# A change to a kernel

A Trainium2 kernel in raw Bass. Each change is traced through the code before it is run; then its result is given, and at the end why.

## The inputs

From the reference program:

~~~python
kernel_name = 'mk_conv_seq_d1_conv_nchw256_r4_8aa79f'
~~~

The reference program's inputs, by name, type and shape:

~~~text
x: float32 [16, 64, 16, 16]
L0_conv_norm1_g: float32 [64]
L0_conv_norm1_b: float32 [64]
L0_conv_in_w: float32 [192, 64]
L0_conv_in_b: float32 [192]
L0_conv_out_w: float32 [64, 64]
L0_conv_out_b: float32 [64]
L0_conv_proj_w: float32 [64, 64]
L0_conv_proj_b: float32 [64]
L0_conv_norm2_g: float32 [64]
L0_conv_norm2_b: float32 [64]
L0_conv_fc1_w: float32 [256, 64]
L0_conv_fc1_b: float32 [256]
L0_conv_fc2_w: float32 [64, 256]
L0_conv_fc2_b: float32 [64]
~~~

## The kernel

This version passes the check below. Parts that the changes do not touch are left out, as marked.

~~~python
from contextlib import ExitStack
import numpy as np
import concourse.bass as bass
from concourse import mybir
F32 = mybir.dt.float32
BF16 = mybir.dt.bfloat16
ALU = mybir.AluOpType
ACT = mybir.ActivationFunctionType
AX = mybir.AxisListType
B, C, HH, WW = 16, 64, 16, 16
WIN, SHIFT = 8, 4
HEADS = 8
D = C // HEADS
HIDDEN = 4 * C
EPS = 1e-6
P = 128
TOK = HH * WW
TILES = B // 2
L = WIN * WIN
BLK = TOK // P
GRP = BLK * 2
SLOTS = 4
RG = SLOTS * D
M2 = HIDDEN // P
STEP = 2 * TOK
STEPS = TILES // 2
ALL = TILES * TOK
QB = 4
VB = 5
AHEAD = 3
NV = 10
B1, BQK, QS, BV, OUTB, PROJB, B2, FC2B, FC1B = 0, 1, 2, 3, 4, 5, 6, 7, 8
E_VEC = 0
E_SEL = E_VEC + NV
E_SPREAD = E_SEL + 6
E_ONES = E_SPREAD + 24
E_SLOT = E_ONES + 32
E_ROW = E_SLOT + SLOTS
E_G1 = E_ROW + 2
E_IN = E_G1 + 2
EARLY = E_IN + 3 * C
LATE = HIDDEN + M2 * C + 2 * P + C
def swin_block_kernel(nc, x_tok_d, x_ch_d, early_d, ident_d, late_d, out_d):
    ctx = ExitStack()
    with ctx:
        def sb(name, shape, dtype=F32):
            return ctx.enter_context(nc.sbuf_tensor(name, shape, dtype))
        def bank(name, n=1):
            return ctx.enter_context(nc.psum_tensor(name, [P, n, 512], F32))
        def sem(name):
            return ctx.enter_context(nc.semaphore(name))
# ... lines 52 to 82 left out
        minus_sel = sb("minus_sel", [P, 6, L], BF16)
        zeros = sb("zeros", [P, P])
        stats1 = sb("stats1", [P, 2, GRP, 6])
        mv1 = sb("mv1", [P, 2, GRP, 2])
# ... lines 87 to 92 left out
        masked = sb("masked", [P, QB, SLOTS, 2, TOK])
        vz = sb("vz", [P, VB, 2, BLK, HEADS, 4 * D])
        row_max = sb("row_max", [P, 2, 32])
        max_t = sb("max_t", [P, 2, 32])
        max_x = sb("max_x", [P, 2, 2, 2 * TOK], BF16)
        probs = sb("probs", [P, 2, 1024])
        sums = sb("sums", [P, 16, 32])
        recip = sb("recip", [P, 16, 2])
        attn_tok = sb("attn_tok", [P, 16, 16])
        attn = sb("attn", [P, TOK])
        y_both = sb("y_both", [P, 2, ALL])
        y_all = y_both[:, 0, :]
        y_sq = y_both[:, 1, :]
        y_part = sb("y_part", [P, TOK])
        y_mean = sb("y_mean", [P, L])
        y_msq = sb("y_msq", [P, L])
        y_var_row = sb("y_var_row", [P, L])
        y_var = sb("y_var", [P, BLK, 32])
        rstd2 = sb("rstd2", [P, BLK, 2])
        rstd2_x = sb("rstd2_x", [P, 2, BLK, P])
        z_all = sb("z_all", [P, ALL])
        hidden = sb("hidden", [P, 2, M2, 2, STEP])
        result = sb("result", [P, 2, STEP])
        ps_s = bank("ps_s", 2)
        ps_t = bank("ps_t", 2)
        ps_m = bank("ps_m", 2)
        ps_u = bank("ps_u")
        ps_o = bank("ps_o")
        early_loaded = sem("early_loaded")
        ident_loaded = sem("ident_loaded")
        late_loaded = sem("late_loaded")
        xch_loaded = sem("xch_loaded")
        zeros_set = sem("zeros_set")
        half_set = sem("half_set")
        mean_w_set = sem("mean_w_set")
        masked_zeroed = [sem(f"masked_zeroed{i}") for i in range(QB)]
        vz_zeroed = sem("vz_zeroed")
        vz_zeroed_act = sem("vz_zeroed_act")
        vz_zeroed_dve = sem("vz_zeroed_dve")
        vz_set = sem("vz_set")
        bias_product_done = sem("bias_product_done")
        b_qk_made = sem("b_qk_made")
        w_in_scaled = sem("w_in_scaled")
        w_in_mean_done = sem("w_in_mean_done")
        w_qkv_made = sem("w_qkv_made")
        minus_sel_made = sem("minus_sel_made")
        late_products_done = sem("late_products_done")
        late_weights_made = sem("late_weights_made")
        w_fc1_scaled = sem("w_fc1_scaled")
        w_fc1_mean_done = sem("w_fc1_mean_done")
        w_fc1_made = sem("w_fc1_made")
        x_stats_done = sem("x_stats_done")
        x_moments_done = sem("x_moments_done")
        x_var_done = sem("x_var_done")
        x_rstd_done = sem("x_rstd_done")
        x_scaled = sem("x_scaled")
        x_first_var_done = sem("x_first_var_done")
        x_first_scaled = sem("x_first_scaled")
        x_transposed = sem("x_transposed")
        xn_copied = sem("xn_copied")
        qk_projected = sem("qk_projected")
        v_projected = sem("v_projected")
        qk_first_copied = sem("qk_first_copied")
        qk_copied = sem("qk_copied")
        v_copied = sem("v_copied")
        k_masked_dve = sem("k_masked_dve")
        k_masked_act = sem("k_masked_act")
        q_masked_act = sem("q_masked_act")
        k_masked = [sem(f"k_masked{i}") for i in range(QB)]
        q_masked = [sem(f"q_masked{i}") for i in range(QB)]
        scores_done = sem("scores_done")
        max_found = sem("max_found")
# ... lines 165 to 193 left out
        XTOK = [(0, 1), (1, 2), (2, 4), (4, 8)]
        def bf16_high(ap):
            return ap.bitcast(BF16).rearrange("q (i b) -> q i b", b=2)[:, :, 1]
        def xtok_load(k):
            return next(i for i, (a, b) in enumerate(XTOK) if a <= k < b)
        def tile_ok(k):
            return 0 <= k < TILES
        def tokens(k):
            return slice(k * TOK, (k + 1) * TOK)
        def qb(k):
            return (k + 1) % QB
        PAIRED = (3, 5)
        def score_bank(k, w):
            return ps_t if k == 0 and w == 1 else ps_s
        def scores_t_bank(k, w):
            return ps_m if k >= TILES - 3 and w == 1 else ps_t
        SPLIT = (TILES - 5, TILES - 4)
        def store_parts(s):
            return [(0, STEP // 2), (STEP // 2, STEP)] if s == STEPS - 1 else [(0, STEP)]
        def spread_bank(k):
            if k < TILES - 4:
                return ps_m[:, 1, :]
            return (ps_u[:, 0, 0:], ps_u[:, 0, TOK:], ps_o[:, 0, 0:], ps_o[:, 0, TOK:])[k - TILES + 4]
        def fc1_bank(s, m):
            return (ps_s, ps_t, ps_m)[(2 * s + m) % 3]
        def fc2_bank(s, a=0):
            return ps_o if s == 2 else ps_m if a else ps_u
        block = ctx.enter_context(nc.Block())
        @block.sync
        def _(sp):
            def mask_heads(k, dst, src, done, heads=SLOTS, tiles=1):
                b, last = qb(k), k + tiles - 1
                sp.wait_ge(qk_copied, last + 1)
                if k < QB:
                    sp.wait_ge(masked_zeroed[k], 1)
                if last >= QB:
                    sp.wait_ge(scores_shifted, 2 * (last - QB) + 2)
                for h in range(heads):
                    sp.dma_start(masked[dst + h:dst + C:SLOTS, b:b + tiles, h],
                                 qk[src + h:src + C:SLOTS, b:b + tiles]).then_inc(done, 16)
# ... lines 234 to 236 left out
            for k in range(1, TILES):
                mask_heads(k, 0, C, k_masked[k % QB], 2 if k in (1, 2) else SLOTS)
                if k - 1 in PAIRED:
                    mask_heads(k - 1, C, 0, q_masked[(k - 1) % QB], tiles=2)
                elif k not in PAIRED:
                    mask_heads(k, C, 0, q_masked[k % QB])
            for s in range(STEPS):
# ... lines 244 to 249 left out
        def _(pe):
            def warm_up(products, ps=ps_t):
                for _ in range(products):
                    nc.tensor.matmul(ps[:, 0, 0:P], zeros[:], zeros[:], start=True, stop=True)
            def x_transpose(k):
                if k == 0:
                    pe.wait_ge(x_first_scaled, 1)
                    pe.wait_ge(ident_loaded, 16)
                else:
                    pe.wait_ge(x_scaled, k)
                if k >= 1:
                    pe.wait_ge(v_copied, 2 * k)
                for n in range(BLK):
                    ins = nc.tensor.transpose(ps_m[:, 0, n * P:(n + 1) * P],
                                              xhat[:, k % 2, n * P:(n + 1) * P], ident)
                ins.then_inc(x_transposed, 1)
            def project_qk(k):
                pe.wait_ge(xn_copied, k + 1)
                if k >= 2 * AHEAD + 1:
                    pe.wait_ge(z_done, k - 2 * AHEAD)
                for w in range(2):
                    r = slice(C * w, C * w + C)
                    for s in range(2):
                        ins = nc.tensor.matmul(ps_m[C * s:C * s + C, w, 0:TOK], w_qkv[r, C * s:C * s + C],
                                               xn[r, k % 2, :], start=True, stop=True, tile_position=(C * w, C * s))
                ins.then_inc(qk_projected, 1)
            def project_v(k):
                if k == 0:
                    pe.wait_ge(qk_copied, 1)
                for n in range(BLK):
                    for w in range(2):
                        r = slice(C * w, C * w + C)
                        for u in range(2):
                            t = slice((2 * n + u) * L, (2 * n + u + 1) * L)
                            ins = nc.tensor.matmul(ps_m[C * u:C * u + C, w, TOK + n * C:TOK + (n + 1) * C],
                                                   xn[r, k % 2, t], w_qkv[r, 2 * C:3 * C],
                                                   start=True, stop=True, tile_position=(C * w, C * u))
                ins.then_inc(v_projected, 1)
            def project_qkv(k):
                project_qk(k)
                project_v(k)
            def score_unit(ps, base, stationary, k, w, n, g, u):
                b = qb(k)
                r = base + RG * g
                t = slice((2 * n + u) * L, (2 * n + u + 1) * L)
                o = L * (u if base else u ^ g)
                return nc.tensor.matmul(ps[o:o + L, g, n * TOK:(n + 1) * TOK], qk[r:r + RG, b, w, t],
                                        masked[r:r + RG, b, :, w, t], start=(n == 0), stop=True,
                                        skip_group_check=True, tile_position=(r, o))
            def scores_ready(k, w):
                if k == 0:
                    pe.wait_ge(k_masked_dve, w + 1)
                    pe.wait_ge(k_masked_act, w + 1)
                elif w == 0:
                    pe.wait_ge(k_masked[k % QB], 64 * (k // QB) + (0, 32, 32, 64)[k % QB])
                if k == 1 and w == 0:
                    pe.wait_ge(k_masked_dve, 3)
                if k == 2 and w == 0:
                    pe.wait_ge(k_masked_act, 3)
                if k >= 1:
                    pe.wait_ge(max_found, 2 * k + w)
            def scores_t_ready(k, w):
                if w == 0:
                    j = k - 1 if k - 1 in PAIRED else k
                    pe.wait_ge(q_masked[j % QB], {0: 32, 5: 128, 7: 128}.get(j, 64))
                if k == 0:
# ... lines 316 to 320 left out
                if scores_t_bank(k, w) is ps_m:
                    pe.wait_ge(z_done, k - 3)
                    if k == TILES - 3:
                        pe.wait_ge(v_copied, 2 * TILES)
                    else:
                        pe.wait_ge(probs_done, 2 * k)
            def scores(k, w):
                scores_ready(k, w)
                for n in range(BLK):
                    for g in range(2):
                        for u in range(2):
                            ins = score_unit(score_bank(k, w), 0, qk, k, w, n, g, u)
                ins.then_inc(scores_done, 1)
# ... lines 334 to 342 left out
                    for g in range(2):
                        for u in range(2):
                            score_unit(scores_t_bank(j, v), C, qk, j, v, n, g, u)
            def scores_t(j, w):
                scores_t_ready(j, w)
                for n in range(BLK):
                    for g in range(2):
                        for u in range(2):
                            score_unit(scores_t_bank(j, w), C, qk, j, w, n, g, u)
            def shift_scores(k, w):
                pe.wait_ge(max_spread, 2 * k + w + 1)
                if k + w == 0:
                    pe.wait_ge(minus_sel_made, 1)
                for e in range(2 if k == 0 else 1):
                    for g in range(2):
                        for u in range(2):
                            r = L * (u ^ g)
                            t = scores_t_bank(k, w)[L * u:L * u + L, g, :]
                            if k == 0:
                                ins = nc.tensor.matmul(t.rearrange("q (c e i) -> q c e i", c=8, e=2)[:, :, e, :],
                                                       minus_sel[r:r + L, 2 * e + g, :],
                                                       max_x[r:r + L, 0, w, 0:TOK].rearrange("q (c i) -> q c i", c=8),
                                                       start=False, stop=True, skip_group_check=True, tile_position=(r, L * u))
                            else:
                                ins = nc.tensor.matmul(t, minus_sel[r:r + L, 4 + g, :], max_x[r:r + L, k % 2, w, :],
                                                       start=False, stop=True, skip_group_check=True, tile_position=(r, L * u))
                ins.then_inc(scores_shifted, 1)
            def weigh_values(k, w):
                pe.wait_ge(probs_done, 2 * k + w + 1)
                if w == 0:
                    pe.wait_ge(v_copied, 2 * k + 2)
                    if k >= 1:
                        pe.wait_ge(sums_transposed, k)
                    if k == 0:
                        pe.wait_ge(vz_set, 2)
                u5 = ps_u[:, 0, :].rearrange("q (w n e g i) -> q w n e g i", w=2, n=BLK, e=2, g=2)
                for g in range(2):
                    for n in range(BLK):
                        for h in range(SLOTS):
                            c = ((g * BLK + n) * SLOTS + h) * L
                            ins = nc.tensor.matmul(u5[32 * h:32 * h + 32, w, n, :, g, :],
                                                   vz[:, k % VB, w, n, SLOTS * g + h, :], probs[:, w, c:c + L],
                                                   start=True, stop=True, tile_position=(0, 32 * h))
                ins.then_inc(values_weighed, 1)
            def project_out(k):
                pe.wait_ge(attn_done, k + 1)
                if k == 0:
                    pe.wait_ge(late_weights_made, 6)
                    pe.wait_ge(w_fc1_made, 1)
                if k >= 1:
                    pe.wait_ge(y_var_row_done, k)
                for j in range(4):
                    u, c = j // 2, 32 * (j % 2)
                    ins = nc.tensor.matmul(ps_o[32 * j:32 * j + 32, 0, 0:TOK], w_out[:, u, c:c + 32], attn[:],
                                           start=True, stop=True, tile_position=(0, 32 * j))
                ins.then_inc(out_projected, 1)
            def y_sum(k):
                pe.wait_ge(y_done, k + 1)
                pe.wait_ge(y_squared, k + 1)
                for j in range(4):
                    c = k * TOK + L * j
                    ins = nc.tensor.matmul(ps_o[32 * j:32 * j + 32, 0, 0:2 * L], ones2, y_both[:, :, c:c + L],
                                           start=True, stop=True, tile_position=(0, 32 * j))
                ins.then_inc(y_summed, 1)
            def y_spread(k):
                pe.wait_ge(y_rstd_wide, k + 1)
                if k < 2:
                    pe.wait_ge(v_copied, 2 * (k + 2 * AHEAD + 1))
                    if k == 1:
                        pe.wait_ge(z_done, 1)
                elif k < TILES - 4:
                    pe.wait_ge(probs_done, 2 * (k + 4))
                elif k == TILES - 4:
                    pe.wait_ge(sums_transposed, TILES)
                elif k == TILES - 2:
                    pe.wait_ge(y_var_done, TILES)
                for n in range(BLK):
# ... lines 420 to 451 left out
            def late_products_out():
                pe.wait_ge(late_loaded, 16)
                pe.wait_ge(b_qk_made, 1)
                nc.tensor.matmul(ps_o[:, 0, 0:C], out_w_x, proj_w_t, start=True, stop=True)
                for w in range(2):
                    nc.tensor.matmul(ps_o[C * w:C * w + C, 0, C:C + 1], proj_w_t, vec[0:C, OUTB:OUTB + 1],
                                     start=True, stop=True)
            def late_products_bias():
                for m in range(M2):
                    nc.tensor.matmul(ps_o[:, 0, C + 1 + m:C + 2 + m], w_fc1_t[0:C, m * P:(m + 1) * P],
                                     vec[0:C, B2:B2 + 1], start=True, stop=True)
                nc.tensor.matmul(ps_o[:, 0, C + 3:C + 4], w_v_x, vec[0:C, B1:B1 + 1],
                                 start=True, stop=True).then_inc(late_products_done, 1)
            def fc1_mean():
                pe.wait_ge(w_fc1_scaled, 1)
                pe.wait_ge(late_weights_made, 5)
                nc.tensor.matmul(ps_o[:, 0, TOK:2 * TOK], mean_w[:], w_fc1_s[:],
                                 start=True, stop=True).then_inc(w_fc1_mean_done, 1)
            def bias_of_v():
                pe.wait_ge(late_weights_made, 5)
                for w in range(2):
                    ins = nc.tensor.matmul(ps_o[C * w:C * w + C, 0, C + 4:C + 5], w_out[:, 0, :], b_v[:],
                                           start=True, stop=True)
                ins.then_inc(late_products_done, 1)
            def first_slot():
                scores_t(0, 0)
                x_transpose(2)
                shift_scores(0, 0)
                project_qkv(2)
                scores_both(1, 0, 0, 1)
                shift_scores(0, 1)
                x_transpose(3)
                weigh_values(0, 0)
                scores(1, 1)
                project_qkv(3)
                late_products_bias()
            def slot(t):
                more = tile_ok(t + 1)
                if more:
                    scores_both(t + 1, 0, t, 0)
                else:
                    scores_t(t, 0)
                if t == 1:
                    x_transpose(AHEAD + 1)
                if t >= TILES - 2:
                    y_spread(t - AHEAD - 1)
                shift_scores(t, 0)
                if t == 1:
                    weigh_values(0, 1)
                if tile_ok(t + AHEAD):
                    project_qkv(t + AHEAD)
                if t >= 2:
                    weigh_values(t - 1, 1)
                    project_out(t - 2)
                if more:
                    scores_both(t + 1, 1, t, 1)
                else:
                    scores_t(t, 1)
                shift_scores(t, 1)
                if t == 1:
                    fc1_mean()
                    bias_of_v()
                if tile_ok(t + AHEAD + 1):
                    x_transpose(t + AHEAD + 1)
                if AHEAD <= t < TILES - 3:
                    y_spread(t - AHEAD)
                weigh_values(t, 0)
                if t >= 2:
                    y_sum(t - 2)
            pe.wait_ge(zeros_set, 1)
            warm_up(8)
            pe.wait_ge(early_loaded, 16)
            nc.tensor.matmul(ps_o[:, 0, 0:1], w_in_t[0:C, 0:2 * C], vec[0:C, B1:B1 + 1],
                             start=True, stop=True).then_inc(bias_product_done, 1)
            warm_up(3)
            pe.wait_ge(mean_w_set, 1)
            pe.wait_ge(w_in_scaled, 1)
            nc.tensor.matmul(ps_u[:, 0, 0:3 * C], mean_w[:], w_scaled[:],
                             start=True, stop=True).then_inc(w_in_mean_done, 1)
            warm_up(1)
            x_transpose(0)
            warm_up(2)
            pe.wait_ge(w_qkv_made, 1)
            project_qk(0)
            late_products_out()
            warm_up(2)
            project_v(0)
            scores(0, 0)
            x_transpose(1)
            scores(0, 1)
            project_qkv(1)
            warm_up(2, ps_u)
            first_slot()
            for t in range(1, TILES):
                slot(t)
            fc1(0, 0)
            fc1(0, 1)
            weigh_values(TILES - 1, 1)
            project_out(TILES - 2)
            fc1(1, 0)
            y_spread(TILES - 4)
            y_spread(TILES - 3)
            y_sum(TILES - 2)
            fc1(1, 1)
            project_out(TILES - 1)
            fc1(2, 0)
            y_sum(TILES - 1)
            fc2(0)
            fc1(2, 1)
            y_spread(TILES - 2)
            y_spread(TILES - 1)
            fc2(1)
            fc1(3, 0)
            fc1(3, 1)
            fc2(2)
            fc2(3)
        @block.vector
        def _(dve):
            def groups(ap):
                return ap.rearrange("q (n c) -> q n c", n=GRP)
            def ln1_stats(k):
                b = k % 2
                dve.wait_ge(xtok_loaded[xtok_load(k)], 16)
                if k >= 3:
                    dve.wait_ge(x_var_done, k - 2)
                for n in range(GRP):
                    c = k * TOK + n * C
                    nc.vector.bn_stats(stats1[:, b, n, :], x_tok[:, c:c + C]).then_inc(x_stats_done, 1)
                dve.wait_ge(x_stats_done, GRP * k + GRP)
                for n in range(GRP):
                    ins = nc.vector.bn_aggr(mv1[:, b, n, :], stats1[:, b, n, :])
                ins.then_inc(x_moments_done, 1)
            def ln1_var_first():
                dve.wait_ge(x_moments_done, 1)
                nc.vector.tensor_scalar(var1[:, 0, :], mv1[:, 0, :, 1], EPS, None, op0=ALU.add).then_inc(x_first_var_done, 1)
            def ln1_scale_first():
                dve.wait_ge(x_rstd_done, 1)
                nc.vector.tensor_tensor(groups(xhat[:, 0, :]), groups(x_tok[:, tokens(0)]),
                                        rstd1[:, 0, :].unsqueeze(2).to_broadcast([P, GRP, C]),
                                        op=ALU.mult).then_inc(x_first_scaled, 1)
            def find_max(k, w):
                dve.wait_ge(scores_done, 2 * k + w + 1)
                if k >= 1:
                    dve.wait_ge(max_transposed, 2 * k + w - 1)
                nc.vector.tensor_reduce(row_max[:, w, 0:16],
                                        score_bank(k, w)[:].rearrange("q g (h j) -> q (g h) j", j=L),
                                        axis=AX.X, op=ALU.max).then_inc(max_found, 1)
            def split_max(k, w):
                dve.wait_ge(max_found, 2 * k + w + 1)
                nc.vector.tensor_tensor(row_max[:, w, 16:32], row_max[:, w, 0:16], bf16_high(row_max[:, w, 0:16]),
                                        op=ALU.subtract).then_inc(max_split, 1)
            def transpose_max(k, w):
                dve.wait_ge(max_split, 2 * k + w + 1)
                if k >= 1:
                    dve.wait_ge(max_spread, 2 * k + w - 1)
                nc.vector.transpose(max_t[:, w, :], row_max[:, w, :]).then_inc(max_transposed, 1)
            def transpose_sums(k):
                dve.wait_ge(values_weighed, 2 * k + 2)
                if k >= 1:
                    dve.wait_ge(attn_scaled, k)
                nc.vector.transpose(sums[:].rearrange("q n r -> q (n r)"), ps_u[:, 0, :]).then_inc(sums_transposed, 1)
            def invert_sums(k):
                dve.wait_ge(sums_transposed, k + 1)
                nc.vector.reciprocal(recip[:], sums[:, :, 2 * D:2 * D + 2]).then_inc(recip_done, 1)
            def scale_attn(k):
                dve.wait_ge(recip_done, k + 1)
                if k >= 1:
                    dve.wait_ge(attn_done, k)
                nc.vector.tensor_tensor(attn_tok[:].rearrange("q n (u d) -> q n u d", u=2),
                                        sums[:, :, 0:2 * D].rearrange("q n (u d) -> q n u d", u=2),
                                        recip[:].unsqueeze(3).to_broadcast([P, 16, 2, D]),
                                        op=ALU.mult).then_inc(attn_scaled, 1)
            def transpose_attn(k):
                dve.wait_ge(attn_scaled, k + 1)
                if k >= 1:
                    dve.wait_ge(out_projected, k)
                nc.vector.transpose(attn[:], attn_tok[:].rearrange("q n e -> q (n e)")).then_inc(attn_done, 1)
            def residual(k):
                dve.wait_ge(out_projected, k + 1)
                if k == 0:
                    dve.wait_ge(xch_loaded, 16)
                    dve.wait_ge(late_weights_made, 6)
                nc.vector.scalar_tensor_tensor(y_all[:, tokens(k)], ps_o[:, 0, 0:TOK], b_out[:, 0:1], x_ch[:, tokens(k)],
                                               op0=ALU.add, op1=ALU.add).then_inc(y_done, 1)
# ... lines 636 to 651 left out
            def ln2_scale(k):
                dve.wait_ge(y_rstd_spread, k + 2 if k in (TILES - 4, TILES - 2) else k + 1)
                nc.vector.tensor_tensor(z_all[:, tokens(k)].rearrange("q (j b i) -> q j b i", j=4, b=BLK),
                                        y_all[:, tokens(k)].rearrange("q (j b i) -> q j b i", j=4, b=BLK),
                                        spread_bank(k)[:, 0:TOK].rearrange("q (b j i) -> q j b i", j=4, b=BLK),
                                        op=ALU.mult).then_inc(z_done, 1)
            def mask_k_first(w):
                if w == 0:
                    dve.wait_ge(qk_first_copied, 1)
                else:
                    dve.wait_ge(qk_copied, 1)
                for h in range(3):
                    ins = nc.vector.tensor_scalar(masked[0:C, qb(0), h, w], qk[C:P, qb(0), w], slot_mask[C:P, h:h + 1], None,
                                                  op0=ALU.mult)
                ins.then_inc(k_masked_dve, 1)
            def late_biases():
                dve.wait_ge(late_weights_made, 2)
                nc.vector.tensor_tensor(b_fc1[:], ps_o[:, 0, C + 1:C + 1 + M2], vec[:, FC1B:FC1B + M2],
                                        op=ALU.add).then_inc(late_weights_made, 1)
                nc.vector.tensor_tensor(b_out[:], ps_o[:, 0, C:C + 1], vec[:, PROJB:PROJB + 1],
                                        op=ALU.add).then_inc(late_weights_made, 1)
                nc.vector.tensor_tensor(b_v[:], ps_o[:, 0, C + 3:C + 4], vec[:, BV:BV + 1],
                                        op=ALU.add).then_inc(late_weights_made, 1)
            def late_bias():
                dve.wait_ge(late_weights_made, 5)
                dve.wait_ge(late_products_done, 2)
                nc.vector.tensor_tensor(b_out[:], b_out[:], ps_o[:, 0, C + 4:C + 5], op=ALU.add).then_inc(late_weights_made, 1)
                dve.wait_ge(w_fc1_mean_done, 1)
                dve.wait_ge(w_fc1_scaled, 1)
                nc.vector.tensor_tensor(w_fc1[:], w_fc1_s[:], ps_o[:, 0, TOK:2 * TOK],
                                        op=ALU.subtract).then_inc(w_fc1_made, 1)
            def spread_max_first(w):
                dve.wait_ge(max_transposed, w + 1)
                nc.vector.tensor_tensor(max_x[:, 0, w, 0:TOK].rearrange("q (c i) -> q c i", c=8),
                                        bf16_high(max_t[:, w, :]).unsqueeze(1).to_broadcast([P, 8, 32]),
                                        spread8.unsqueeze(2).to_broadcast([P, 8, 32]),
                                        op=ALU.mult).then_inc(max_spread, 1)
            def mask_k_half():
                dve.wait_ge(qk_copied, 2)
                dve.wait_ge(masked_zeroed[1], 1)
                for h in (2, 3):
                    ins = nc.vector.tensor_scalar(masked[0:C, qb(1), h], qk[C:P, qb(1)], slot_mask[C:P, h:h + 1], None,
                                                  op0=ALU.mult)
                ins.then_inc(k_masked_dve, 1)
# ... lines 696 to 704 left out
            def slot(t):
                if AHEAD < t < TILES - 2:
                    ln2_scale(t - AHEAD - 1)
                if tile_ok(t - AHEAD):
                    ln2_var(t - AHEAD)
                if tile_ok(t + 1):
                    find_max(t + 1, 0)
                if t == 1:
                    late_biases()
                if t >= TILES - 2:
                    ln2_scale(t - AHEAD - 1)
                if t >= 1 and tile_ok(t + AHEAD + 2):
                    ln1_stats(t + AHEAD + 2)
                if tile_ok(t - 1):
                    transpose_sums(t - 1)
                if tile_ok(t + 1):
                    split_max(t + 1, 0)
                if tile_ok(t - 2) and t - 2 not in SPLIT:
                    residual(t - 2)
                if tile_ok(t + 1):
                    transpose_max(t + 1, 0)
                if t == 0:
                    ln1_stats(5)
                if tile_ok(t - 1):
                    invert_sums(t - 1)
                if tile_ok(t + 1):
                    find_max(t + 1, 1)
                if tile_ok(t - 1):
                    scale_attn(t - 1)
                if tile_ok(t + 1):
                    split_max(t + 1, 1)
                if tile_ok(t + 1):
                    transpose_max(t + 1, 1)
                if tile_ok(t - 1):
                    transpose_attn(t - 1)
                if t == 1:
                    late_bias()
            nc.vector.memset(zeros[:], 0.0).then_inc(zeros_set, 1)
            nc.vector.memset(mean_w[:], 1.0 / P).then_inc(mean_w_set, 1)
            nc.vector.memset(masked[:, qb(0)].rearrange("q h w t -> q (h w t)"), 0.0).then_inc(masked_zeroed[0], 1)
            nc.vector.memset(vz[:, 1].rearrange("q w n h e -> q (w n h e)"), 0.0).then_inc(vz_zeroed_dve, 1)
            ln1_stats(0)
            ln1_var_first()
            dve.wait_ge(early_loaded, 16)
            nc.vector.tensor_scalar(w_scaled[:, 0:C], w_in_t[:, 0:C], g1, float(D) ** -0.5,
                                    op0=ALU.mult, op1=ALU.mult)
            nc.vector.tensor_scalar(w_scaled[:, C:3 * C], w_in_t[:, C:3 * C], g1, None,
                                    op0=ALU.mult).then_inc(w_in_scaled, 1)
            ln1_stats(1)
            ln1_scale_first()
            dve.wait_ge(w_in_mean_done, 1)
            dve.wait_ge(w_in_scaled, 1)
            nc.vector.tensor_tensor(w_qkv[:], w_scaled[:], ps_u[:, 0, 0:3 * C], op=ALU.subtract).then_inc(w_qkv_made, 1)
            dve.wait_ge(bias_product_done, 1)
            nc.vector.tensor_scalar(b_qk[:], ps_o[:, 0, 0:1], vec[:, BQK:BQK + 1], vec[:, QS:QS + 1],
                                    op0=ALU.add, op1=ALU.mult).then_inc(b_qk_made, 1)
            ln1_stats(2)
            ln1_stats(3)
            mask_k_first(0)
            mask_k_first(1)
            find_max(0, 0)
            find_max(0, 1)
            split_max(0, 0)
            transpose_max(0, 0)
            spread_max_first(0)
            mask_k_half()
            split_max(0, 1)
            transpose_max(0, 1)
            spread_max_first(1)
            ln1_stats(4)
            for t in range(TILES):
                slot(t)
            ln2_var(TILES - 3)
            transpose_sums(TILES - 1)
            invert_sums(TILES - 1)
            residual(TILES - 2)
            scale_attn(TILES - 1)
            transpose_attn(TILES - 1)
            ln2_scale(TILES - 4)
            ln2_scale(TILES - 3)
            ln2_var(TILES - 2)
            residual(TILES - 1)
            ln2_var(TILES - 1)
            finish(0)
            ln2_scale(TILES - 2)
            ln2_scale(TILES - 1)
            finish(1)
            finish(2)
            finish(3)
        @block.scalar
        def _(act):
            def copy_xn(k):
                act.wait_ge(x_transposed, k + 1)
                if k >= 2:
                    act.wait_ge(v_projected, k - 1)
                nc.scalar.activation(xn[:, k % 2, :], ps_m[:, 0, 0:TOK], ACT.Copy).then_inc(xn_copied, 1)
            def copy_qk(k):
                act.wait_ge(v_projected, k + 1)
                if k >= QB:
                    act.wait_ge(scores_shifted, 2 * (k - QB) + 2)
                nc.scalar.activation(qk[:, qb(k)], ps_m[:, :, 0:TOK], ACT.Identity,
                                     bias=b_qk[:, 0:1]).then_inc(qk_copied, 1)
            def copy_qk_first():
                act.wait_ge(qk_projected, 1)
                act.wait_ge(b_qk_made, 1)
                for w in range(2):
                    nc.scalar.activation(qk[:, qb(0), w], ps_m[:, w, 0:TOK], ACT.Identity,
                                         bias=b_qk[:, 0:1]).then_inc(qk_copied if w else qk_first_copied, 1)
            def copy_v(k):
                act.wait_ge(v_projected, k + 1)
                if k in (0, VB - 1):
                    act.wait_ge(vz_zeroed, 2 if k else 1)
                elif k == 1:
                    act.wait_ge(vz_zeroed_dve, 1)
                elif k < VB:
                    act.wait_ge(vz_zeroed_act, k - 1)
                if k >= VB:
                    act.wait_ge(values_weighed, 2 * (k - VB) + 2)
                for u in range(2):
                    r = slice(L * u, L * u + L)
                    nc.scalar.activation(
                        vz[r, k % VB, :, :, :, D * u:D * u + D].rearrange("q w n h d -> q w (n h) d"),
                        ps_m[r, :, TOK:TOK + P].rearrange("q w (m d) -> q w m d", d=D),
                        ACT.Copy).then_inc(v_copied, 1)
            def exponentiate(k, w):
                act.wait_ge(scores_shifted, 2 * k + w + 1)
                if k >= 1:
                    act.wait_ge(values_weighed, 2 * (k - 1) + w + 1)
                nc.scalar.activation(probs[:, w, :], scores_t_bank(k, w)[:].rearrange("q g c -> q (g c)"), ACT.Exp).then_inc(probs_done, 1)
            def bias_y(k):
                act.wait_ge(out_projected, k + 1)
                if k > SPLIT[0]:
                    act.wait_ge(y_done, k)
                nc.scalar.activation(y_part[:], ps_o[:, 0, 0:TOK], ACT.Identity, bias=b_out[:, 0:1]).then_inc(y_part_done, 1)
            def square_y(k):
                act.wait_ge(y_done, k + 1)
                nc.scalar.activation(y_sq[:, tokens(k)], y_all[:, tokens(k)], ACT.Square).then_inc(y_squared, 1)
            def mask_k_first():
                act.wait_ge(qk_copied, 1)
                act.wait_ge(masked_zeroed[0], 1)
                for w in range(2):
                    nc.scalar.activation(masked[0:C, qb(0), 3, w], qk[C:P, qb(0), w], ACT.Copy,
                                         scale=slot_mask[C:P, 3:4]).then_inc(k_masked_act, 1)
            def mask_k_half():
                act.wait_ge(qk_copied, 3)
                act.wait_ge(masked_zeroed[2], 1)
                for h in (2, 3):
                    ins = nc.scalar.activation(masked[0:C, qb(2), h], qk[C:P, qb(2)], ACT.Copy, scale=slot_mask[C:P, h:h + 1])
                ins.then_inc(k_masked_act, 1)
            def late_weights():
                act.wait_ge(late_products_done, 1)
                for u in range(2):
                    nc.scalar.activation(w_out[:, u, :], ps_o[:, 0, 0:C], ACT.Copy,
                                         scale=row_mask[:, u:u + 1]).then_inc(late_weights_made, 1)
            def mask_q_first(w):
                for h in (2, 3):
                    ins = nc.scalar.activation(masked[C:P, qb(0), h, w], qk[0:C, qb(0), w], ACT.Copy, scale=slot_mask[0:C, h:h + 1])
                ins.then_inc(q_masked_act, 1)
            def square_mean(k):
                act.wait_ge(y_summed, k + 1)
                if k >= 1:
                    act.wait_ge(y_var_row_done, k)
                nc.scalar.activation(y_msq[:], ps_o[:, 0, 0:L], ACT.Square).then_inc(y_msq_done, 1)
            def gelu(s, m):
                act.wait_ge(fc1_done, 2 * s + m + 1)
                if s == 0 and m == 0:
                    act.wait_ge(late_weights_made, 3)
                if s >= 2:
                    act.wait_ge(fc2_done, s - 1)
                nc.scalar.activation(hidden[:, s % 2, m], fc1_bank(s, m)[:], ACT.Gelu,
                                     bias=b_fc1[:, m:m + 1]).then_inc(gelu_done, 1)
            def slot(t):
                exponentiate(t, 0)
                if tile_ok(t + AHEAD):
                    copy_qk(t + AHEAD)
                    copy_v(t + AHEAD)
                if t - 2 in SPLIT:
                    bias_y(t - 2)
                if tile_ok(t - 2):
                    square_y(t - 2)
                exponentiate(t, 1)
                if tile_ok(t + AHEAD + 1):
                    copy_xn(t + AHEAD + 1)
                if tile_ok(t - 2):
                    square_mean(t - 2)
            act.dma_start(early[:], early_d).then_inc(early_loaded, 16)
            act.dma_start(ident_sb[:], ident_d).then_inc(ident_loaded, 16)
            for i, (a, b) in enumerate(XTOK[2:], 2):
                act.dma_start(x_tok[:, a * TOK:b * TOK], x_tok_d[:, a * TOK:b * TOK]).then_inc(xtok_loaded[i], 16)
                if i == 2:
                    act.dma_start(late[:], late_d).then_inc(late_loaded, 16)
            act.dma_start(x_ch[:], x_ch_d).then_inc(xch_loaded, 16)
            act.wait_ge(early_loaded, 16)
            nc.scalar.activation(minus_sel[:], sel6.unsqueeze(2).to_broadcast([P, 6, L]), ACT.Copy).then_inc(minus_sel_made, 1)
            act.wait_ge(zeros_set, 1)
            for b in (2, 3):
                nc.scalar.activation(vz[:, b].rearrange("q w n h e -> q (w n h e)"), zeros[:, 0:1].to_broadcast([P, 1024]),
                                     ACT.Copy).then_inc(vz_zeroed_act, 1)
            copy_xn(0)
            copy_qk_first()
            mask_k_first()
            copy_v(0)
            mask_q_first(0)
            copy_xn(1)
            mask_q_first(1)
            copy_qk(1)
            copy_v(1)
            act.wait_ge(late_loaded, 16)
            nc.scalar.activation(w_fc1_s[:], w_fc1_t, ACT.Copy, scale=g2).then_inc(w_fc1_scaled, 1)
            copy_xn(2)
            exponentiate(0, 0)
            copy_qk(2)
            copy_v(2)
            exponentiate(0, 1)
            copy_xn(3)
            mask_k_half()
            copy_qk(3)
            copy_v(3)
            late_weights()
            copy_xn(4)
            for t in range(1, TILES):
                slot(t)
            gelu(0, 0)
            square_y(TILES - 2)
            gelu(0, 1)
            gelu(1, 0)
            square_y(TILES - 1)
            gelu(1, 1)
            for s in range(2, STEPS):
                for m in range(M2):
                    gelu(s, m)
        @block.gpsimd
        def _(pool):
            def groups(ap):
                return ap.rearrange("q (n c) -> q n c", n=GRP)
            def ln1_rstd(k):
                b = k % 2
                if k == 0:
                    pool.wait_ge(x_first_var_done, 1)
                else:
                    pool.wait_ge(x_moments_done, k + 1)
                    nc.gpsimd.tensor_scalar(var1[:, b, :], mv1[:, b, :, 1], 1.0, EPS,
                                            op0=ALU.mult, op1=ALU.add).then_inc(x_var_done, 1)
                    pool.wait_ge(x_var_done, k)
                nc.gpsimd.tensor_tensor(rstd1[:, b, :], var1[:, b, :], minus_half[:], op=ALU.pow).then_inc(x_rstd_done, 1)
            def ln1_scale(k):
                b = k % 2
                pool.wait_ge(x_rstd_done, k + 1)
                if k >= 2:
                    pool.wait_ge(x_transposed, k - 1)
                nc.gpsimd.tensor_tensor(groups(xhat[:, b, :]), groups(x_tok[:, tokens(k)]),
                                        rstd1[:, b, :].unsqueeze(2).to_broadcast([P, GRP, C]),
                                        op=ALU.mult).then_inc(x_scaled, 1)
            def spread_max(k, w):
                pool.wait_ge(max_transposed, 2 * k + w + 1)
                if k >= 2:
                    pool.wait_ge(scores_shifted, 2 * (k - 2) + w + 1)
                nc.gpsimd.tensor_tensor(max_x[:, k % 2, w, :].rearrange("q (n i) -> q n i", n=16),
                                        bf16_high(max_t[:, w, :]).unsqueeze(1).to_broadcast([P, 16, 32]),
                                        spread16.unsqueeze(2).to_broadcast([P, 16, 32]),
                                        op=ALU.mult).then_inc(max_spread, 1)
            def ln2_rstd(k):
                pool.wait_ge(y_var_done, k + 1)
                if k >= 1:
                    pool.wait_ge(y_rstd_wide, k)
                nc.gpsimd.tensor_tensor(rstd2[:], y_var[:, :, 0:2],
                                        minus_half[:].rearrange("q (n w) -> q n w", n=BLK), op=ALU.pow).then_inc(y_rstd_done, 1)
            def ln2_widen(k):
                pool.wait_ge(y_rstd_done, k + 1)
                if k >= 2:
                    pool.wait_ge(y_rstd_spread, k - 1)
                nc.gpsimd.tensor_scalar(rstd2_x[:, k % 2].rearrange("q w (u c) -> q w u c", u=2),
                                        rstd2[:].unsqueeze(3).to_broadcast([P, BLK, 2, C]), 1.0, None,
                                        op0=ALU.mult).then_inc(y_rstd_wide, 1)
            def residual(k):
                pool.wait_ge(y_part_done, k - SPLIT[0] + 1)
                nc.gpsimd.tensor_tensor(y_all[:, tokens(k)], y_part[:], x_ch[:, tokens(k)], op=ALU.add).then_inc(y_done, 1)
            def set_ones():
                pool.wait_ge(vz_zeroed, 2)
                pool.wait_ge(vz_zeroed_dve, 1)
                pool.wait_ge(vz_zeroed_act, 2)
                v = vz[:].rearrange("q b w n h e -> q (b w n h) e")
                for u in range(2):
                    nc.gpsimd.memset(v[L * u:L * u + L, :, 2 * D + u:2 * D + u + 1], 1.0).then_inc(vz_set, 1)
                    pool.wait_ge(vz_set, u + 1)
            def zero_values(b):
                nc.gpsimd.memset(vz[:, b].rearrange("q w n h e -> q (w n h e)"), 0.0).then_inc(vz_zeroed, 1)
            def slot(t):
                if t >= 1:
                    spread_max(t, 1)
                if tile_ok(t - AHEAD):
                    ln2_rstd(t - AHEAD)
                    ln2_widen(t - AHEAD)
                if t - 2 in SPLIT:
                    residual(t - 2)
                if tile_ok(t + 1):
                    spread_max(t + 1, 0)
                if tile_ok(t + AHEAD + 2):
                    ln1_rstd(t + AHEAD + 2)
                    ln1_scale(t + AHEAD + 2)
            def zero_masked(k):
                nc.gpsimd.memset(masked[:, qb(k)].rearrange("q h w t -> q (h w t)"), 0.0).then_inc(masked_zeroed[k], 1)
            nc.gpsimd.memset(minus_half[:], -0.5).then_inc(half_set, 1)
            zero_masked(1)
            zero_masked(2)
            zero_values(0)
            pool.wait_ge(half_set, 1)
            ln1_rstd(0)
            ln1_rstd(1)
            ln1_scale(1)
            pool.wait_ge(early_loaded, 16)
            ln1_rstd(2)
            ln1_scale(2)
            pool.wait_ge(max_found, 1)
            zero_masked(3)
            ln1_rstd(3)
            ln1_scale(3)
            zero_values(VB - 1)
            set_ones()
            ln1_rstd(4)
            ln1_scale(4)
            for t in range(TILES):
                slot(t)
            for k in range(TILES - 3, TILES):
                ln2_rstd(k)
                ln2_widen(k)
def kernel(**inputs):
    import concourse.bacc as bacc
    from concourse.bass_utils import run_bass_kernel_spmd
    a = {k.replace("L0_conv_", ""): np.asarray(v) for k, v in inputs.items()}
    f = a["x"].dtype
    xr = np.roll(a["x"], (-SHIFT, -SHIFT), (2, 3)).reshape(2, TILES, C, HH // WIN, WIN, WW // WIN, WIN)
    x_ch = xr.transpose(5, 2, 1, 0, 3, 4, 6).reshape(P, ALL)
    x_tok = xr.transpose(5, 4, 6, 1, 3, 0, 2).reshape(P, ALL)
    q = np.arange(P)
    ident = np.eye(P, dtype=f)
    row_ch = (q // D // 2 % 2 * SLOTS + q // 32) * D + q % D
    qk_ch = (q % C // 32 * SLOTS + q % SLOTS) * D + q % 32 // SLOTS
    slot_mask = np.zeros((P, SLOTS), f)
    slot_mask[q, q % SLOTS] = 1
    in_w = np.concatenate([a["in_w"][qk_ch[:C]], a["in_w"][C + qk_ch[:C]], a["in_w"][2 * C:]], 0)
    sel6 = np.zeros((P, 6), f)
    sel6[q, q // 32 % 2 * 2 + q % 16 // 8] = -1
    sel6[q, 4 + q % 16 // 8] = -1
    spread8 = np.zeros((P, 8), f)
    spread8[q, q % 8] = 1
    spread16 = np.zeros((P, 8, 2), f)
    spread16[q, q % 8, q // 32 % 2] = 1
    ones2 = np.zeros((P, 32), f)
    ones2[q, q // C] = 1.0 / C
    row_mask = np.zeros((P, 2), f)
    row_mask[q, q // D % 2] = 1
    def twice(v):
        return np.concatenate([v, v], 0)
    in_b = a["in_b"]
# ... lines 1060 to 1071 left out
    for name, v in (("x_tok_d", x_tok), ("x_ch_d", x_ch), ("early_d", early), ("ident_d", ident), ("late_d", late)):
        arrays[name] = np.ascontiguousarray(v)
        args.append(nc.dram_tensor(name, v.shape, mybir.dt.from_np(v.dtype), kind="ExternalInput").ap())
    args.append(nc.dram_tensor("out_d", (P, ALL), F32, kind="ExternalOutput").ap())
# ... lines 1076 to 1081 left out
~~~

## The check

Each version is built for the chip and then run in the instruction-level simulator with its race detector on. The run must end, and the outputs must be finite and agree with the reference within bounds. A version can fail by a data race, a semaphore race, a deadlock, NaN or inf, wrong values, a read of memory that it has not written, or a refusal by the build. The simulator fills memory that was never written with NaN and refuses most reads of bytes that still belong to an earlier tile.

## Change 1, to the kernel above

~~~diff
--- before.py
+++ after.py
@@ -128,7 +128,6 @@
         masked_zeroed = [sem(f"masked_zeroed{i}") for i in range(QB)]
         vz_zeroed = sem("vz_zeroed")
         vz_zeroed_act = sem("vz_zeroed_act")
-        vz_zeroed_dve = sem("vz_zeroed_dve")
         vz_set = sem("vz_set")
         bias_product_done = sem("bias_product_done")
         b_qk_made = sem("b_qk_made")
@@ -374,7 +373,7 @@
                     if k >= 1:
                         pe.wait_ge(sums_transposed, k)
                     if k == 0:
-                        pe.wait_ge(vz_set, 2)
+                        pe.wait_ge(vz_set, 4 if k else 2)
                 u5 = ps_u[:, 0, :].rearrange("q (w n e g i) -> q w n e g i", w=2, n=BLK, e=2, g=2)
                 for g in range(2):
                     for n in range(BLK):
@@ -523,18 +522,17 @@
             pe.wait_ge(early_loaded, 16)
             nc.tensor.matmul(ps_o[:, 0, 0:1], w_in_t[0:C, 0:2 * C], vec[0:C, B1:B1 + 1],
                              start=True, stop=True).then_inc(bias_product_done, 1)
-            warm_up(3)
+            warm_up(1)
             pe.wait_ge(mean_w_set, 1)
             pe.wait_ge(w_in_scaled, 1)
             nc.tensor.matmul(ps_u[:, 0, 0:3 * C], mean_w[:], w_scaled[:],
                              start=True, stop=True).then_inc(w_in_mean_done, 1)
+            x_transpose(0)
             warm_up(1)
-            x_transpose(0)
-            warm_up(2)
             pe.wait_ge(w_qkv_made, 1)
             project_qk(0)
             late_products_out()
-            warm_up(2)
+            warm_up(1)
             project_v(0)
             scores(0, 0)
             x_transpose(1)
@@ -742,7 +740,6 @@
             nc.vector.memset(zeros[:], 0.0).then_inc(zeros_set, 1)
             nc.vector.memset(mean_w[:], 1.0 / P).then_inc(mean_w_set, 1)
             nc.vector.memset(masked[:, qb(0)].rearrange("q h w t -> q (h w t)"), 0.0).then_inc(masked_zeroed[0], 1)
-            nc.vector.memset(vz[:, 1].rearrange("q w n h e -> q (w n h e)"), 0.0).then_inc(vz_zeroed_dve, 1)
             ln1_stats(0)
             ln1_var_first()
             dve.wait_ge(early_loaded, 16)
@@ -750,7 +747,6 @@
                                     op0=ALU.mult, op1=ALU.mult)
             nc.vector.tensor_scalar(w_scaled[:, C:3 * C], w_in_t[:, C:3 * C], g1, None,
                                     op0=ALU.mult).then_inc(w_in_scaled, 1)
-            ln1_stats(1)
             ln1_scale_first()
             dve.wait_ge(w_in_mean_done, 1)
             dve.wait_ge(w_in_scaled, 1)
@@ -758,8 +754,8 @@
             dve.wait_ge(bias_product_done, 1)
             nc.vector.tensor_scalar(b_qk[:], ps_o[:, 0, 0:1], vec[:, BQK:BQK + 1], vec[:, QS:QS + 1],
                                     op0=ALU.add, op1=ALU.mult).then_inc(b_qk_made, 1)
+            ln1_stats(1)
             ln1_stats(2)
-            ln1_stats(3)
             mask_k_first(0)
             mask_k_first(1)
             find_max(0, 0)
@@ -767,6 +763,7 @@
             split_max(0, 0)
             transpose_max(0, 0)
             spread_max_first(0)
+            ln1_stats(3)
             mask_k_half()
             split_max(0, 1)
             transpose_max(0, 1)
@@ -812,12 +809,10 @@
                                          bias=b_qk[:, 0:1]).then_inc(qk_copied if w else qk_first_copied, 1)
             def copy_v(k):
                 act.wait_ge(v_projected, k + 1)
-                if k in (0, VB - 1):
-                    act.wait_ge(vz_zeroed, 2 if k else 1)
-                elif k == 1:
-                    act.wait_ge(vz_zeroed_dve, 1)
+                if k == 1:
+                    act.wait_ge(vz_zeroed_act, 1)
                 elif k < VB:
-                    act.wait_ge(vz_zeroed_act, k - 1)
+                    act.wait_ge(vz_zeroed, k if k else 1)
                 if k >= VB:
                     act.wait_ge(values_weighed, 2 * (k - VB) + 2)
                 for u in range(2):
@@ -897,9 +892,8 @@
             act.wait_ge(early_loaded, 16)
             nc.scalar.activation(minus_sel[:], sel6.unsqueeze(2).to_broadcast([P, 6, L]), ACT.Copy).then_inc(minus_sel_made, 1)
             act.wait_ge(zeros_set, 1)
-            for b in (2, 3):
-                nc.scalar.activation(vz[:, b].rearrange("q w n h e -> q (w n h e)"), zeros[:, 0:1].to_broadcast([P, 1024]),
-                                     ACT.Copy).then_inc(vz_zeroed_act, 1)
+            nc.scalar.activation(vz[:, 1].rearrange("q w n h e -> q (w n h e)"), zeros[:, 0:1].to_broadcast([P, 1024]),
+                                 ACT.Copy).then_inc(vz_zeroed_act, 1)
             copy_xn(0)
             copy_qk_first()
             mask_k_first()
@@ -979,18 +973,17 @@
             def residual(k):
                 pool.wait_ge(y_part_done, k - SPLIT[0] + 1)
                 nc.gpsimd.tensor_tensor(y_all[:, tokens(k)], y_part[:], x_ch[:, tokens(k)], op=ALU.add).then_inc(y_done, 1)
-            def set_ones():
-                pool.wait_ge(vz_zeroed, 2)
-                pool.wait_ge(vz_zeroed_dve, 1)
-                pool.wait_ge(vz_zeroed_act, 2)
-                v = vz[:].rearrange("q b w n h e -> q (b w n h) e")
+            def set_ones(first, last):
+                pool.wait_ge(vz_zeroed, last - 1)
+                if first == 0:
+                    pool.wait_ge(vz_zeroed_act, 1)
+                v = vz[:, first:last].rearrange("q b w n h e -> q (b w n h) e")
                 for u in range(2):
                     nc.gpsimd.memset(v[L * u:L * u + L, :, 2 * D + u:2 * D + u + 1], 1.0).then_inc(vz_set, 1)
-                    pool.wait_ge(vz_set, u + 1)
             def zero_values(b):
                 nc.gpsimd.memset(vz[:, b].rearrange("q w n h e -> q (w n h e)"), 0.0).then_inc(vz_zeroed, 1)
             def slot(t):
-                if t >= 1:
+                if t >= 2:
                     spread_max(t, 1)
                 if tile_ok(t - AHEAD):
                     ln2_rstd(t - AHEAD)
@@ -1007,9 +1000,9 @@
             nc.gpsimd.memset(minus_half[:], -0.5).then_inc(half_set, 1)
             zero_masked(1)
             zero_masked(2)
-            zero_values(0)
             pool.wait_ge(half_set, 1)
             ln1_rstd(0)
+            zero_values(0)
             ln1_rstd(1)
             ln1_scale(1)
             pool.wait_ge(early_loaded, 16)
@@ -1017,13 +1010,20 @@
             ln1_scale(2)
             pool.wait_ge(max_found, 1)
             zero_masked(3)
+            zero_values(2)
+            zero_values(3)
             ln1_rstd(3)
             ln1_scale(3)
+            set_ones(0, VB - 1)
             zero_values(VB - 1)
-            set_ones()
+            set_ones(VB - 1, VB)
+            spread_max(1, 0)
             ln1_rstd(4)
             ln1_scale(4)
-            for t in range(TILES):
+            spread_max(1, 1)
+            ln1_rstd(5)
+            ln1_scale(5)
+            for t in range(1, TILES):
                 slot(t)
             for k in range(TILES - 3, TILES):
                 ln2_rstd(k)
~~~

### Trace

1. The hunks, in order.
- Semaphore `vz_zeroed_dve` is removed.
- `weigh_values`: the wait becomes `vz_set >= (4 if k else 2)`, still nested under `if w == 0:` and `if k == 0:`.
- PE prologue: fewer `warm_up` matmuls into `ps_t`; one now follows `x_transpose(0)`.
- DVE: the memset of `vz[:, 1]` is removed.
- DVE: `ln1_stats(1)` moves after `b_qk`; `ln1_stats(3)` moves after `spread_max_first(0)`.
- `copy_v`: k=1 waits `vz_zeroed_act >= 1`; other k < 5 wait `vz_zeroed >= (k if k else 1)`.
- ACT zeroes `vz[:, 1]` only, in place of slots 2 and 3.
- Pool: `set_ones(first, last)` on a slot range, without the waits on `vz_set`; `spread_max(t, 1)` only for t >= 2.
- Pool prologue: `zero_values` for 0, 2, 3, 4; two `set_ones` calls; the work of slot 0 and `spread_max(1, 1)` are hoisted; the loop starts at t=1.

2. Zeroing of `vz` against `copy_v`. Pool increments `vz_zeroed` by zeroing slot 0 (1), slot 2 (2), slot 3 (3), slot 4 (4). `copy_v` waits: k=0 for 1, k=2 for 2, k=3 for 3, k=4 for 4. Each value matches its slot. k=1 waits on `vz_zeroed_act >= 1`, ACT's single zeroing of slot 1. All five slots have a zero writer ahead of the value copy. The ACT operand `zeros[:, 0:1].to_broadcast([P, 1024])` matches 2·2·8·32 = 1024 elements per slot.

3. `set_ones`. `set_ones(0, 4)` waits `vz_zeroed >= 3` (slots 0, 2, 3) and `vz_zeroed_act >= 1` (slot 1), then raises `vz_set` to 1 and 2. `set_ones(4, 5)` waits `vz_zeroed >= 4` and raises `vz_set` to 3 and 4. The two memsets of a call cover partitions 0:64 column 16 and partitions 64:128 column 17, which are disjoint, so the dropped `pool.wait_ge(vz_set, u + 1)` guarded no shared byte. `copy_v` writes columns 0:8 and 8:16, disjoint from 16 and 17. `vz[:, first:last]` merges `(b w n h)` at stride 32, a contiguous range.

4. Readers of the ones. `weigh_values(k, w)` reads `vz[:, k % VB, w, n, SLOTS * g + h, :]`, all 32 columns. The wait on `vz_set` sits under `if k == 0:`, so `4 if k else 2` always gives 2. That covers slots 0 to 3 for every later PE instruction. Does any chain order the slot-4 memsets (`vz_set` 3 and 4) before `weigh_values(4, 0)`? No printed line waits on `vz_set` for 3 or 4.
- `v_copied >= 10` leads to `copy_v(4)`, which waits `vz_zeroed >= 4`. That increment comes from the zeroing, which precedes the ones memsets.
- `probs_done >= 9` leads to `exponentiate(4, 0)`, `shift_scores(4, 0)` and `max_spread >= 9`, raised by Pool's `spread_max(4, 0)`, many Pool instructions after the memsets. Even `shift_scores(1, 0)` waits `max_spread >= 3`, from `spread_max(1, 0)`, the instruction directly after them.
- Does a later Pool completion imply the earlier one? The Trainium skill, "GPSIMD Engine Reference", states that an instruction completes when reads and writes are done on all eight cores, and that each core starts the next instruction once it has finished its share of the previous one. `spread_max` runs on all 128 partitions, so its completion follows every core's share of the memsets. The page's warning concerns a Pool reader of another core's partitions; here the reader is PE behind a semaphore. The suspicion closes on `pe.wait_ge(max_spread, 2 * k + w + 1)`.

5. Cycles from the later zeroing. `zero_values(2)` and `(3)` now follow `pool.wait_ge(max_found, 1)`. `find_max(0, 0)` needs `scores(0, 0)`, which needs `mask_k_first` on DVE and ACT. On DVE, `ln1_stats(1)` and `(2)` come first and wait only on loads and their own counts. On ACT, `copy_v(2)` comes well after `mask_k_first`. `copy_v(0)` waits on `zero_values(0)`, which follows `ln1_rstd(0)`, fed by `ln1_var_first`. No loop forms here.

6. Pool `ln1_rstd(3)` waits `x_moments_done >= 4`, now raised after `spread_max_first(0)`. DVE reaches it through `find_max(0, 1)`, waiting `scores_done >= 2`; PE's `scores(0, 1)` follows `x_transpose(1)`, which needs `x_scaled >= 1` and `v_copied >= 2`, both earlier work. `ln1_stats(3)` waits `x_var_done >= 1` from `ln1_rstd(1)`, which also guards the reuse of `mv1[:, 1]`. `ln1_scale(3)` waits `x_transposed >= 2`. `set_ones(0, 4)` then runs, before PE's `weigh_values(0, 0)` needs it.

7. The hoisted `spread_max(1, 0)` now precedes `ln1_rstd(4)` and `ln1_scale(4)`. It waits `max_transposed >= 3`, from DVE `slot(0)`: `find_max(1, 0)` needs `scores_done >= 3`, taken to come from `scores_both(1, 0, 0, 1)` in `first_slot`. The body of `scores_both` and part of `scores_t_ready` are left out. `scores_ready(1, 0)` needs `k_masked_dve >= 3` from `mask_k_half`, which sits behind `ln1_stats(3)` and depends only on earlier work. Nothing on that path needs `x_scaled >= 4`; `x_transpose(4)` is in PE `slot(1)`. `transpose_max(1, 0)` waits `max_spread >= 1`. `ln1_rstd(4)` needs `ln1_stats(4)`, issued before DVE `slot(0)`.

8. The hoisted `spread_max(1, 1)` now precedes `ln1_rstd(5)`. It waits `max_transposed >= 4`: `find_max(1, 1)` needs `scores(1, 1)` in `first_slot`, after `weigh_values(0, 0)`; `transpose_max(1, 1)` waits `max_spread >= 2`. Before them DVE runs `ln1_stats(5)`, waiting `x_var_done >= 3`, already given. `ln1_scale(5)` waits `x_transposed >= 4` (`x_transpose(3)`). Pool `slot(1)` then runs `spread_max(2, 0)` and `ln1_rstd(6)`. Its DVE source `transpose_max(2, 0)` follows `ln1_stats(6)`, waiting `x_var_done >= 4`, and precedes `ln1_stats(7)`, waiting 5. Both are raised in the prologue.

9. Counts. `max_spread`: DVE gives 1 and 2, Pool gives (1,0)=3, (1,1)=4, (2,0)=5, (2,1)=6, up to (7,1)=16, each equal to `2k + w + 1`. Pool's first increment waits `max_transposed >= 3`; DVE's second comes from `spread_max_first(1)`, issued ahead of `transpose_max(1, 0)` as before the change. `x_rstd_done`, `x_scaled` and `x_var_done` keep the order 1 to 7. `x_stats_done` keeps tile order, so `GRP * k + GRP` is still 8, 12, 16 for k = 1, 2, 3.

10. Neighbours. `ln1_stats(2)` now directly follows `ln1_stats(1)`. It writes `stats1[:, 0]` after waiting, inside `ln1_stats(1)`, on later DVE counts; `mv1[:, 0]` was read by `ln1_var_first`, whose increment precedes `x_rstd_done >= 1`, waited in `ln1_scale_first`. `ln1_stats(3)` rewrites `stats1[:, 1]` after `x_var_done >= 1`, which follows `x_moments_done >= 2`. The removed DVE memset carried no wait. The warm-ups write `ps_t[:, 0]`, which no other engine touches before `scores(0, 1)`. No memory is added.

11. Weighing. The zero waits match their slots, the counts agree and no cycle appears in the printed lines. The riskiest new access is PE's read of the ones in `vz[:, 4]`, since the intended wait for `vz_set >= 4` is dead code. It is ordered through `pe.wait_ge(max_spread, 2 * k + w + 1)` on later Pool instructions. If that indirect order were not accepted, a data race would be the failure. The forecast is a pass.

Verdict before the run: it passes the check (chance of passing: 72 in 100).

### Result

The version failed with a data race.

~~~text
RaceCondition: Serialization hazard (Pool instruction with Q7 core 4 writing SBUF partitions 64-79 then Pool instruction with Q7 core 0 writing SBUF partitions 64-79): the earlier instruction is Pool instruction #22 and engine Pool is only synchronized with Pool instructions through #21 when the current instruction issues; two Q7 cores both reading, or both writing, the same 16 SBUF partitions at the same time can corrupt data and hang the Pool engine (seen on trn2 hardware). Make the Pool engine wait for the earlier instruction's completion before it issues the current one.
Earlier instruction:
I-1873 :  PL TensorTensor wait:S[x_transposed]>=2 out=[dt.float32@xhat_set+256:[[512, 128], [1, 256]]] in=[dt.float32@x_tok_set+768:[[2048, 128], [1, 256]], dt.float32@rstd1_set+4:[[8, 128], [1, 4], [0, 64]]] op=AluOpType.mult  update:S[x_scaled]++1
Current instruction:
I-1877 :  PL Memset out=[dt.float32@vz_set+327697:[[5120, 64], [32, 128]]] mode=Const constant=1065353216  update:S[vz_set]++1
~~~

## Trying a fix

The message pairs Pool's `ln1_scale(3)` (#22: Q7 core 4 writes partitions 64-79 of `xhat`) with the `u = 1` memset of `set_ones(0, VB - 1)`. That output starts at 327697 = 64 * 5120 + 17, so its core 0 serves partitions 64-79. The waits on `vz_zeroed` and `vz_zeroed_act` do not cover #22; the wait on `x_rstd_done` before it reaches only #21. Before the change, `set_ones()` waited for the zeroing directly in front of it. Calling `set_ones(0, VB - 1)` after `ln1_scale(3)` set off this fault. Dropping `pool.wait_ge(vz_set, u + 1)` leaves the same slip before `zero_values(VB - 1)` and before `spread_max(1, 0)`, both full width. A repair must drain Pool on both sides of each `u = 1` memset: `x_scaled >= 3` before the first, `vz_set >= 2` and `>= 4` after the calls.

~~~diff
--- before.py
+++ after.py
@@ -978,7 +978,9 @@
                 if first == 0:
                     pool.wait_ge(vz_zeroed_act, 1)
+                    pool.wait_ge(x_scaled, 3)
                 v = vz[:, first:last].rearrange("q b w n h e -> q (b w n h) e")
                 for u in range(2):
                     nc.gpsimd.memset(v[L * u:L * u + L, :, 2 * D + u:2 * D + u + 1], 1.0).then_inc(vz_set, 1)
+                pool.wait_ge(vz_set, 2 if first == 0 else 4)
             def zero_values(b):
                 nc.gpsimd.memset(vz[:, b].rearrange("q w n h e -> q (w n h e)"), 0.0).then_inc(vz_zeroed, 1)
~~~

`ln1_scale(1)`, `(2)` and `(3)` raise `x_scaled` to 3, so the first wait covers #22. The second call already waits for `zero_values(VB - 1)` through `vz_zeroed >= 4`. The waits for 2 and 4 on `vz_set` separate the shifted memsets from the full-width writes that follow. Every new wait counts increments of earlier Pool instructions, so no cycle arises. The remaining risk is another hazard from the moved statistics or zeroing that this error hid; a pass is likely. Chance of passing: 86 in 100.

The patched version passed the check.

The run confirms that the data race is gone; it was not run on a chip. The patch cures the fault. It puts back a wait on `vz_set` after the last memset of each call and leaves out the one between the two memsets of a call. Only the wait for `x_scaled >= 3` bears on the reported pair; the waits on `vz_set` rest on the rule, since no run tried the two added lines apart. "A repair must drain Pool" is too strong in its `x_scaled >= 3`: a wait for a zeroing issued after `ln1_scale(3)` would do too.

## Why change 1 failed

The deciding rule comes from the message: two Q7 cores may not both write, or both read, the same 16 partitions at once, even in different tensors. In the kernel before the change, the wait for `vz_zeroed >= 2` protected the ones memsets from earlier Pool work, and the waits on `vz_set` kept later work off them.

The Trainium skill, "GPSIMD Engine Reference", says that consecutive Pool instructions are no barrier between cores. On a chip, whether the two cores meet depends on timing.

The trace in hindsight. Step 3 stopped too early: the memsets are "disjoint, so the dropped `pool.wait_ge(vz_set, u + 1)` guarded no shared byte". That holds of the bytes, but the step took it to settle whether the wait was needed, and it did not ask which core serves which partitions. The reported pair came from calling `set_ones(0, VB - 1)` behind `ln1_scale(3)` with no Pool wait left that covers `ln1_scale(3)` before the `u = 1` memset; the dropped wait of the `u = 0` pass stood between the two memsets. The printed code hinted otherwise: the passing kernel fenced the Pool write starting at partition 64, `v[L * u:L * u + L, ...]`, on both sides, though it shares no byte with the u=0 memset before it or with `ln1_rstd(4)` after it.

Step 6 noted after `ln1_scale(3)` that "`set_ones(0, 4)` then runs" without asking what Pool had last waited for. Step 10, "Neighbours", visited no adjacent Pool pair around the memsets. Step 4 set aside the warning about cores because the reader there was PE. Step 11 called PE's read of the ones in `vz[:, 4]` the riskiest new access, while the reported pair lies wholly on Pool.

The semaphore counts in steps 2, 8 and 9 recount correctly. The wait for `vz_set >= 4` in `weigh_values`, which step 4 found dead, is still dead in the patched version, which passed; Pool now waits for that count itself before `spread_max(1, 0)`.

To carry over. When a change adds, moves or reorders GpSimd compute instructions, or removes or weakens a wait that GpSimd makes, look for pairs whose operands start at different partitions, so that different cores serve the same 16 partitions. If both read or both write those partitions, in any tensor, Pool must have waited for the earlier one to complete before it issues the later one; disjoint bytes do not settle it. A pair in which the same core serves the shared partitions needs no wait for this hazard.
